# A change to a kernel

A Trainium2 kernel in raw Bass. Each change is traced through the code before it is run; then its result is given, and at the end why.

## The inputs

From the reference program:

~~~python
kernel_name = 'mk_gps_d2_gnn_r16_e8c618'
~~~

The reference program's inputs, by name, type and shape:

~~~text
x: float32 [3125, 256]
src: int32 [100000]
dst: int32 [100000]
edge_type_64: int32 [100000]
edge_weight: float32 [100000]
edge_weight_n2: float32 [100000]
L0_gnn_query_emb: float32 [256]
L0_gnn_Wq: float32 [256, 256]
L0_gnn_bq: float32 [256]
L0_gnn_Wk: float32 [256, 256]
L0_gnn_bk: float32 [256]
L0_gnn_Wv: float32 [256, 256]
L0_gnn_bv: float32 [256]
L0_gnn_rel_w: float32 [64, 64]
L0_gnn_Wo: float32 [256, 256]
L0_gnn_bo: float32 [256]
L0_gnn_gamma: float32 [256]
L0_gnn_beta: float32 [256]
L0_mix_Wq: float32 [4, 256, 256]
L0_mix_Wk: float32 [4, 256, 256]
L0_mix_Wv: float32 [4, 256, 256]
L0_mix_Wo: float32 [4, 256, 256]
L0_mix_bo: float32 [4, 256]
L0_mix_ln1_g: float32 [4, 256]
L0_mix_ln1_b: float32 [4, 256]
L0_mix_W1: float32 [4, 256, 1024]
L0_mix_b1: float32 [4, 1024]
L0_mix_W2: float32 [4, 1024, 256]
L0_mix_b2: float32 [4, 256]
L0_mix_ln2_g: float32 [4, 256]
L0_mix_ln2_b: float32 [4, 256]
L0_ffn_gate_w: float32 [256, 16]
L0_ffn_gate_b: float32 [16]
L0_ffn_w1: float32 [16, 256, 512]
L0_ffn_w2: float32 [16, 256, 512]
L0_ffn_w3: float32 [16, 512, 256]
L1_gnn_gamma: float32 [256]
L1_gnn_beta: float32 [256]
L1_gnn_W_in: float32 [256, 256]
L1_gnn_b_in: float32 [256]
L1_gnn_W_out: float32 [256, 256]
L1_gnn_b_out: float32 [256]
L1_gnn_W_x2i: float32 [512, 512]
L1_gnn_b_x2i: float32 [512]
L1_gnn_W_h2h: float32 [256, 512]
L1_mix_Wqkv: float32 [1536, 256]
L1_mix_Wout: float32 [256, 512]
L1_mix_bout: float32 [256]
L1_ffn_attention_mask: float32 [8, 1, 1, 256]
L1_ffn_wr: float32 [256, 1]
L1_ffn_br: float32 [1]
L1_ffn_w1: float32 [256, 1024]
L1_ffn_b1: float32 [1024]
L1_ffn_w2: float32 [1024, 256]
L1_ffn_b2: float32 [256]
~~~

## The kernel

This version passes the check below. Parts that the changes do not touch are left out, as marked.

~~~python
import struct
import concourse.bass as bass
from concourse import mybir
from contextlib import ExitStack
F32 = mybir.dt.float32
BF16 = mybir.dt.bfloat16
I32 = mybir.dt.int32
ALU = mybir.AluOpType
ACT = mybir.ActivationFunctionType
AX = mybir.AxisListType
ds = bass.ds
N = 3125
D = 256
P = 128
NT = -(-N // P)
TAIL = N - (NT - 1) * P
NU = 4
E = 100000
EP = P
EW = E // EP
EU = -(-E // EP)
EC = -(-EU // 8) * 8
# ... lines 23 to 26 left out
UB = 8
BESIDE = (32, 154, 172, 76)
FRONTS = (tuple(range(0, NT, 2)), tuple(range(12, NT)), (5, 7, 9, 10, 11, 13, 15, 16, 17, 19, 21, 23, 24), tuple(t for t in range(4, NT) if t % 6 != 4))
BACKS = ((3, 3, 3, 3, 2), (3, 3, 3, 3, 2), (3, 3, 3, 3, 2), ())
# ... lines 31 to 40 stand in the diff
RB = 220
SR = RB // 2
MT = 8
NP = NT * P
CELLS = NP * NP
BARE = (4095 << 6) | (1 << 30)
FAR = struct.unpack("<f", struct.pack("<I", 0x7F03FFC0))[0]
# ... lines 48 to 53 stand in the diff
def need(eng, sem, value):
    if not isinstance(value, int) or value > 0:
        eng.wait_ge(sem, value)
# ... lines 57 to 65 left out
def at(t):
    return ds(t, 1)
class LinAtt:
    LH, LD = 8, 64
# ... lines 70 to 73 left out
        sb = lambda name, shape, dt=F32: k.sb(c, "l_" + name, shape, dt)
# ... lines 75 to 102 left out
    def mask(self, pool):
        LD, v = self.LD, self.heads(self.bd[:, :])
        pool.affine_select(out=v, in_=self.heads(self.k.ones[:, :]), compare_op=ALU.is_ge, fill=0.0,
                           base=0, pattern=[[-LD, P // LD], [0, LD]], channel_multiplier=1)
        pool.drain()
        pool.affine_select(out=v, in_=v, compare_op=ALU.is_ge, fill=0.0,
                           base=LD - 1, pattern=[[LD, P // LD], [0, LD]], channel_multiplier=-1).then_inc(self.s_bd, 1)
# ... lines 110 to 124 left out
    def spread(self, dve, j):
        LH, LD = self.LH, self.LD
# ... lines 127 to 254 left out
class Kernel:
# ... lines 256 to 258 left out
        self.sems, self.live = None, []
    def sb(self, ctx, name, shape, dt=F32):
        return ctx.enter_context(self.nc.sbuf_tensor(name, shape, dt))
# ... lines 262 to 269 left out
    def stage(self, build, *args):
        with ExitStack() as self.sems:
            self.live = []
            build(*args)
            with self.nc.Block() as block:
                @block.gpsimd
                def _(pool):
                    for s in self.live:
                        pool.sem_clear(s)
    def dram(self, name, shape, dt=F32):
        return self.nc.dram_tensor(name, shape, dt, kind="Internal").ap()
    def constants(self):
# ... lines 282 to 292 left out
        with scratch, nc.Block() as block:
            @block.gpsimd
            def _(pool):
# ... lines 296 to 300 left out
                pool.affine_select(out=identf[:, :], in_=identf[:, :], compare_op=ALU.not_equal, fill=1.0,
                                   base=0, pattern=[[-1, P]], channel_multiplier=1).then_inc(c_set, 1)
                pool.affine_select(out=lower[:, :], in_=ones[:, :], compare_op=ALU.is_gt, fill=0.0,
                                   base=0, pattern=[[1, P]], channel_multiplier=-1)
# ... lines 305 to 331 left out
    def open_up(self):
        nc, a, XN, RES = self.nc, self.a, self.XN, self.RES
        n = self.sem
        x_in, x_st, x_sd, x_xn, x_set, z_tail = (n(f"x_{x}") for x in ("in", "st", "sd", "xn", "set", "z"))
        s_in, s_pin, s_io, s_cp, s_ior = (n(f"q_{x}") for x in ("in", "pin", "io", "cp", "ior"))
        s_oh, s_hs, s_cnt, s_hd = (n(f"q_{x}") for x in ("oh", "hs", "cnt", "hd"))
        s_p0, s_w1, s_p1, s_bo, s_own, s_pad = (n(f"q_{x}") for x in ("p0", "w1", "p1", "bo", "own", "pad"))
        s_cf, s_ct, s_cr, s_cd, s_park, s_rec = (n(f"q_{x}") for x in ("cf", "ct", "cr", "cd", "park", "rec"))
        HC, HL, HH = 28, 64, N // 64 + 1
        NB = EC // (2 * HC)
        K, SG, SP = self.KEYS, self.SG, self.SP
        with ExitStack() as c:
            sb = lambda name, shape, dt=F32: self.sb(c, "q_" + name, shape, dt)
            X, st = sb("x", [P, NT, D]), sb("stats", [P, NT, 6])
# ... lines 346 to 355 left out
            CNT, FOLD = sb("cnt", [P, 2 * NT]), sb("fold", [P, 2, P])
# ... lines 357 to 362 left out
            with nc.Block() as block:
# ... lines 364 to 373 left out
                def _(pool):
# ... lines 375 to 380 left out
                    pool.affine_select(out=v, in_=self.ones[:, :].rearrange("p (h d) -> p h d", d=32), compare_op=ALU.is_ge, fill=0.0,
                                       base=0, pattern=[[-32, P // 32], [0, 32]], channel_multiplier=1)
                    pool.drain()
                    pool.affine_select(out=v, in_=v, compare_op=ALU.is_ge, fill=0.0,
                                       base=31, pattern=[[32, P // 32], [0, 32]], channel_multiplier=-1)
# ... lines 386 to 398 left out
                def _(dve):
# ... lines 400 to 420 left out
                    live = lambda x: x[0:EP, 0:EC]
# ... lines 422 to 464 left out
                    for j in range(2):
                        rows = slice(j * HL, j * HL + HL)
# ... lines 467 to 493 left out
                def _(act):
# ... lines 495 to 510 left out
                    for h in range(2):
# ... lines 512 to 520 left out
                        for q in range(4 * h, min(4 * h + 4, -(-EC // P))):
                            rows = min(P, EC - q * P)
# ... lines 523 to 532 left out
                def _(pe):
                    pe.wait_ge(s_cf, 1)
                    for q in range(-(-EC // P)):
                        rows = min(P, EC - q * P)
# ... lines 537 to 547 left out
                    halves = CNT[:, :].rearrange("p (t w) -> p w t", w=2)
# ... lines 549 to 577 left out
    def sort_on_dve(self, dve):
        g, halves = 0, 0
# ... lines 580 to 607 left out
        g, halves = 0, 0
# ... lines 609 to 630 left out
        g, halves = 0, 0
# ... lines 632 to 666 left out
        rows = NP // FILL
# ... lines 668 to 675 left out
        s_tr, s_tt, s_mm = (self.sem(f"p_{x}") for x in ("tr", "tt", "mm"))
        s_kv, s_vq = self.sem("p_kv"), self.sem("p_vq")
        s_out = [self.sem(f"p_out{i}") for i in range(2)]
        s_in, s_lin, s_st, s_sf, s_rt, s_half, s_re, s_th, s_tp = (self.sem(f"k_{x}") for x in ("in", "lin", "st", "sf", "rt", "half", "re", "th", "tp"))
# ... lines 680 to 844 left out
        s_set, s_rel, s_oh, s_q, s_k, s_sc, s_d, s_ex, s_va, s_vw, s_a, s_ev = (n(f"a_{x}") for x in (
            "set", "rel", "oh", "q", "k", "sc", "d", "ex", "va", "vw", "a", "ev"))
# ... lines 847 to 849 left out
        s_got, s_out = self.soft_sems("a_got", UB), self.soft_sems("a_out", AU)
# ... lines 851 to 1076 left out
    def att_nodes(self):
        nc = self.nc
        MROW, ACC, NDR = self.MROW, self.ACC, self.NDR
# ... lines 1080 to 1082 left out
        s_oh, s_sc, s_pv, s_acc = (n(f"n_{x}") for x in ("oh", "sc", "pv", "acc"))
        s_xn = n("n_xn")
        s_ld = [n(f"n_ld{i}") for i in range(2)]
        HW = HEADS * (HD + 1)
        NR, PACE, LEAD = SW // ROW, 62, 4
        with ExitStack() as c:
            sb = lambda name, shape, dt=F32: self.sb(c, "n_" + name, shape, dt)
            AR, oh = sb("AR", [P, 2, UB, HW]), sb("oh", [P, UB, P])
            MT, SCN = sb("MT", [P, HEADS, NR]), sb("SCN", [P, 2, HEADS, NR])
# ... lines 1092 to 1300 left out
    def att_out(self):
        nc, a = self.nc, self.a
        ACC, XN, RES = self.ACC, self.XN, self.RES
# ... lines 1304 to 1306 left out
        s_x, s_xr, s_in, s_row, s_tr, s_tt, s_mm, s_g, s_st, s_sd = (n(f"o_{x}") for x in ("x", "xr", "in", "row", "tr", "tt", "mm", "g", "st", "sd"))
        s_rd, s_own = n("o_rd"), n("o_own")
        s_vs = [n(f"o_vs{g}") for g in range(NT // 5)]
        with ExitStack() as c:
            sb = lambda name, shape, dt=F32: self.sb(c, "o_" + name, shape, dt)
            pb = lambda name, shape, dt=F32: self.pb(c, "o_" + name, shape, dt)
            X, VS = sb("X", [P, NT, D]), sb("VS", [P, NT, D])
            W, gamma = sb("W", [P, 2, D]), sb("gamma", [P, D])
            none, rden = sb("none", [P, NT, HEADS]), sb("rden", [P, NT, HEADS])
            row, rowT = sb("rows", [P, 2, D]), sb("rowT", [P, 2, 2, P])
# ... lines 1317 to 1320 left out
            with nc.Block() as block:
                @block.sync
                def _(sp):
                    sp.dma_start(W[:, :, :], a["L0_gnn_Wo"].rearrange("(c p) f -> p c f", p=P)).then_inc(s_in, 16)
                    sp.dma_start(gamma[:, :], a["L0_gnn_gamma"].partition_broadcast(P)).then_inc(s_in, 16)
                    for g in range(NT // 5):
                        part = slice(g * 5, g * 5 + 5)
# ... lines 1328 to 1339 left out
                def _(dve):
# ... lines 1341 to 1346 left out
                    def step(i, u):
                        on, t, r = tile(i, u, 0, NU, NT)
                        if on:
# ... lines 1350 to 1353 left out
                            bare = none[:, at(t), :].squeeze(1).bitcast(I32).unsqueeze(2).to_broadcast([P, HEADS, HD])
# ... lines 1355 to 1430 left out
    def mix0(self):
# ... lines 1432 to 1442 left out
        with ExitStack() as c:
            sb = lambda name, shape, dt=F32: self.sb(c, "m_" + name, shape, dt)
            pb = lambda name, shape, dt=F32: self.pb(c, "m_" + name, shape, dt)
            Wqkv, Wo, brow, st, bd = self.Wqkv, self.Wo, self.brow, self.rst, self.bd
            g1, b1, g2, b2, bf = (self.cols[:, x:x + k] for x, k in ((0, 2), (2, 2), (4, 2), (6, 2), (8, FC)))
            mean, rstd = sb("mean", [P, NT]), sb("rstd", [P, NT])
            row, rowT = sb("rows", [P, 2, D]), sb("rowT", [P, 2, 2, P])
# ... lines 1450 to 1458 left out
            G = QK[:, 0:10, :].rearrange("p t c -> p (t c)").rearrange("p (f n) -> p f n", f=FC)
            hT = QK[:, 10:15, :].rearrange("p t c -> p (t c)")[:, 0:2 * GT * P].rearrange("p (c n) -> p c n", c=2)
            frow = QK[:, 15:18, :].rearrange("p t c -> p (t c)")[:, 0:GT * D].rearrange("p (j d) -> p j d", j=GT)
            crow, same, place = sb("crow", [EP, 2, MT, EP]), sb("same", [EP, 2, 2, MT, EP], BF16), sb("place", [EP, 2, MT])
# ... lines 1463 to 1472 left out
            for layer in range(LAYERS):
# ... lines 1474 to 1479 left out
                base = sum(len(FRONTS[x]) + sum(BACKS[x]) for x in range(layer))
# ... lines 1481 to 1487 left out
                def compare_cells(dve, m):
# ... lines 1489 to 1492 left out
                    for w in range(2):
                        other = self.CELL[:, edges(m)].rearrange("p (q w) -> p q w", w=2)[:, :, 1 - w]
# ... lines 1495 to 1518 left out
                with nc.Block() as block:
                    @block.gpsimd
                    def _(pool):
                        def place(count):
# ... lines 1523 to 1557 left out
                    FRONT, BACK = 16 * 6 * (layer + 1), 16 * 5 * (layer + 1)
                    @block.vector
                    def _(dve):
# ... lines 1561 to 1568 left out
                        def step(i, u):
# ... lines 1570 to 1577 left out
                            if on:
# ... lines 1579 to 1583 left out
                                rows = slice(0, TAIL if t == NT - 1 else P)
# ... lines 1585 to 1646 left out
                        def rows(g):
# ... lines 1648 to 1748 left out
                    def _(pe):
# ... lines 1750 to 1779 left out
                        def step(i, u):
                            on, t, r = tile(i, u, 0, NU, NT)
                            if on:
# ... lines 1783 to 1787 left out
                                rows = slice(0, TAIL if final else P)
# ... lines 1789 to 1857 left out
    def norm_rows(self, dve, mean, rstd, s_st, s_sd, s_xn):
        self.finish_stats(dve, self.rst, mean, rstd, NT).then_inc(s_st, 1)
        dve.wait_ge(s_sd, 1)
        dve.reciprocal(rstd, rstd)
        dve.drain()
        for t in range(NT):
            dve.tensor_scalar(self.XN[:, t, :], self.RES[:, t, :], mean[:, t:t + 1], rstd[:, t:t + 1], ALU.subtract, ALU.mult).then_inc(s_xn, 1)
    def root(self, act, rstd, s_st, s_sd):
        act.wait_ge(s_st, 1)
        act.activation(rstd, rstd, ACT.Sqrt, bias=self.eps[:, :]).then_inc(s_sd, 1)
    def load_expert(self, eng, t, e, part):
        r, a = t % 4, self.a
        if part:
            eng.dma_start(self.W3[:, r, :, :], a["L0_ffn_w3"][at(e), :, :].squeeze(0).rearrange("(c p) f -> p c f", p=P)).then_inc(self.s_w3[r], 16)
        else:
            eng.dma_start(self.W1[:, r, :, :], a["L0_ffn_w1"][at(e), :, :].squeeze(0).rearrange("(c p) f -> p c f", p=P)).then_inc(self.s_w[r], 16)
            eng.dma_start(self.W2[:, r, :, :], a["L0_ffn_w2"][at(e), :, :].squeeze(0).rearrange("(c p) f -> p c f", p=P)).then_inc(self.s_w[r], 16)
    def route(self, ctx, xs_tab):
        nc, a, XN = self.nc, self.a, self.XN
        n = self.sem
        self.XTILE = XTILE = self.sb(ctx, "XTILE", [1, XT], I32)
        self.IDX, self.TOKEN = (self.sb(ctx, x, [P, XT], I32) for x in ("IDX", "TOKEN"))
        self.MINE = self.sb(ctx, "MINE", [P, XT])
# ... lines 1881 to 1888 stand in the diff
            pb = lambda name, shape, dt=F32: self.pb(c, "r_" + name, shape, dt)
            gw, gb = sb("gw", [P, 2, NX]), sb("gb", [P, NX])
            rowT = sb("rowT", [P, 2, 2, P])
            mean, rstd = sb("mean", [P, NT]), sb("rstd", [P, NT])
            LG, TMP, FIRST = sb("LG", [P, NT, NX]), sb("TMP", [P, NT, NX]), sb("FIRST", [P, NT, NX])
            OH1, OH2, OH = sb("OH1", [P, NT, NX]), sb("OH2", [P, NT, NX]), sb("OH", [P, NT, NX])
            m1, m2, ix, sf = (sb(x, [P, NT]) for x in ("m1", "m2", "ix", "sf"))
            TOT, CUM = sb("TOT", [P, NX, NT]), sb("CUM", [P, NX, NT])
# ... lines 1897 to 1903 stand in the diff
            pt = [pb(f"pt{b}", [P, 2, P]) for b in range(2)]
            pl = [pb(f"pl{b}", [P, NX]) for b in range(2)]
            ppf, ptot = pb("ppf", [P, NT, NX]), pb("ptot", [P, NT, NX])
            pid = pb("pid", [P, 512])
# ... lines 1908 to 1910 left out
            with nc.Block() as block:
                @block.sync
# ... lines 1913 to 1919 stand in the diff
                        sp.wait_ge(s_xn, g * 5 + 5)
                        sp.dma_start(slots[:, part, 0:D], XN[:, part, :]).then_inc(s_park, 16)
                    regs = [sp.alloc_register(f"r_x{j}") for j in range(4)]
                    sp.wait_ge(s_xt, 1)
                    sp.load(regs, XTILE[0:1, 0:4])
                    first = [sp.snap(g, min_val=0, max_val=NX - 1) for g in regs]
                    for part in range(2):
                        for t in range(4):
# ... lines 1928 to 1943 stand in the diff
                    def step(i, u):
                        on, t, r = tile(i, u, 0, NU, NT)
                        if on:
                            dve.wait_ge(s_mm, t + 1)
                            dve.tensor_tensor(LG[:, at(t), :], pl[r % 2][:, :], gb[:, :], ALU.add).then_inc(s_lg, 1)
                    steps(dve, NT, NU, 0, step)
                    dve.drain()
                    for m, oh in ((m1, OH1), (m2, OH2)):
                        dve.tensor_reduce(m[:, :], LG[:, :, :], AX.X, ALU.max)
                        dve.drain()
                        dve.tensor_tensor(TMP[:, :, :], LG[:, :, :], wide(m[:, :]), ALU.is_lt)
# ... lines 1955 to 1965 left out
                    dve.tensor_tensor(m2[:, :], m2[:, :], m1[:, :], ALU.subtract).then_inc(s_d, 1)
                    dve.tensor_tensor(OH[:, :, :], OH1[:, :, :], OH2[:, :, :], ALU.add).then_inc(s_oh, 1)
                    dve.wait_ge(s_e, 1)
# ... lines 1969 to 1993 left out
                    for e in range(1, NX):
                        dve.scalar_tensor_tensor(out=xt[:, :], in0=self.iota_t[0:1, 0:XT], scalar=tb[0:1, e:e + 1], in1=xt[:, :], op0=ALU.is_ge, op1=ALU.add)
                        dve.drain()
                    dve.tensor_copy(XTILE[:, :], xt[:, :]).then_inc(s_xt, 1)
                    dve.tensor_scalar(tb[:, :], tb[:, :], float(P), None, ALU.mult)
# ... lines 1999 to 2002 left out
                    for j, oh in enumerate((OH1, OH2)):
                        dve.tensor_tensor(FIRST[:, :, :], TMP[:, :, :], oh[:, :, :], ALU.mult)
# ... lines 2005 to 2011 stand in the diff
                    dve.drain()
                    dve.tensor_copy(SLI[:, :, :], SLF[:, :, :])
# ... lines 2014 to 2020 left out
                    for q in range(2 * NT // CW):
                        part = slice(q * CW, q * CW + CW)
                        over = lambda x, w: flat(x)[:, part].unsqueeze(2).to_broadcast([P, CW, w])
                        dve.tensor_tensor(OT[:, part, :], self.iota_t[:, 0:XT].unsqueeze(1).to_broadcast([P, CW, XT]), over(HIGH, XT), ALU.is_equal)
                        dve.tensor_tensor(OL[:, part, :], self.iota_t[:, :].unsqueeze(1).to_broadcast([P, CW, P]), over(LOW7, P), ALU.is_equal)
# ... lines 2026 to 2035 stand in the diff
                    def step(i, u):
                        on, t, r = tile(i, u, 0, NU, NT)
                        if on:
                            act.wait_ge(s_tr, t + 1)
                            need(act, s_mm, t - 1)
                            act.activation(rowT[:, r % 2, :, :], pt[r % 2][:, :, :], ACT.Copy).then_inc(s_tt, 1)
                    steps(act, NT, NU, 0, step)
                    act.wait_ge(s_d, 1)
                    act.activation(m2[:, :], m2[:, :], ACT.Exp).then_inc(s_e, 1)
                @block.tensor
                def _(pe):
                    pe.wait_ge(s_in, 32)
                    def step(i, u):
                        on, t, r = tile(i, u, 0, NU, NT)
                        if on:
                            b = r % 2
                            pe.wait_ge(s_xn, t + 1)
                            need(pe, s_tt, t - 1)
                            pe.transpose(pt[b][:, 0, :], XN[:, t, 0:P], self.identf[:, :])
                            pe.transpose(pt[b][:, 1, :], XN[:, t, P:], self.identf[:, :]).then_inc(s_tr, 1)
                        on, t, r = tile(i, u, 1, NU, NT)
                        if on:
                            b = r % 2
                            pe.wait_ge(s_tt, t + 1)
# ... lines 2060 to 2062 left out
                            last.then_inc(s_mm, 1)
                    steps(pe, NT, NU, 1, step)
                    pe.wait_ge(s_oh, 1)
                    pe.matmul(ppf[:, :, :], self.lower[:, :], OH[:, :, :], start=True, stop=True)
                    pe.matmul(ptot[:, :, :], self.ones[:, :], OH[:, :, :], start=True, stop=True).then_inc(s_pf, 1)
                    for q in range(2 * NT // CW):
                        pe.wait_ge(s_one, q + 1)
                        for x in range(q * CW, q * CW + CW):
                            last = pe.matmul(pid[:, 0:XT], OL[:, x, :], OT[:, x, :], start=x == 0, stop=x == 2 * NT - 1)
# ... lines 2072 to 2093 stand in the diff
            pt = pb("pt", [P, 2, P])
            ph1, ph2 = [pb(f"ph1{b}", [P, HX]) for b in range(2)], [pb(f"ph2{b}", [P, HX]) for b in range(2)]
            pht = pb("pht", [P, HC, P])
            py = [pb(f"py{b}", [P, D]) for b in range(2)]
            with nc.Block() as block:
                @block.sync
                def _(sp):
                    regs = [sp.alloc_register(f"e_x{j}") for j in range(XU)]
                    ex = [None]
                    def step(i, u):
                        if u % XU == 0 and 0 < i < XT // XU:
                            sp.load(regs, XTILE[0:1, ds(i * XU, XU)])
                            ex[0] = [sp.snap(g, min_val=0, max_val=NX - 1) for g in regs]
                        on, t, r = tile(i, u, 0, XU, XT)
                        if on and t >= XU:
                            e = ex[0][r]
                            need(sp, s_h, t - 3)
                            self.load_expert(sp, t, e, 0)
                            need(sp, s_y, t - 3)
                            self.load_expert(sp, t, e, 1)
                    steps(sp, XT, XU, 0, step)
                @block.gpsimd
# ... lines 2116 to 2123 stand in the diff
                        pool.indirect_dma_start(XS[:, t % XR, :], None, xs_tab, bass.IndirectOffsetOnAxis(self.IDX[:, at(t)], 0)).then_inc(s_x[t % XR], 16)
                        if t >= BACK:
                            give(t - BACK)
# ... lines 2127 to 2133 stand in the diff
                        on, t, r = tile(i, u, 0, XU, XT)
                        if on:
                            b = r % 2
                            dve.wait_ge(s_sl, t + 1)
                            need(dve, s_htr, t - 1)
                            dve.tensor_tensor(hid[:, b, :], sl[:, b, :], ph2[b][:, :], ALU.mult).then_inc(s_hid, 1)
# ... lines 2140 to 2153 stand in the diff
                def _(act):
                    def step(i, u):
                        on, t, r = tile(i, u, 0, XU, XT)
                        if on:
                            act.wait_ge(s_tr, t + 1)
                            need(act, s_h, t - 1)
                            act.activation(xT[:, r % 2, :, :], pt[:, :, :], ACT.Copy).then_inc(s_tt, 1)
                        on, t, r = tile(i, u, 1, XU, XT)
                        if on:
                            act.wait_ge(s_h, t + 1)
                            need(act, s_hid, t - 1)
                            act.activation(sl[:, r % 2, :], ph1[r % 2][:, :], ACT.Silu).then_inc(s_sl, 1)
                        on, t, r = tile(i, u, 2, XU, XT)
                        if on:
                            act.wait_ge(s_htr, t + 1)
                            need(act, s_y, t - 1)
                            act.activation(hidT[:, r % 2, :, :], pht[:, :, :], ACT.Copy).then_inc(s_ht, 1)
                    steps(act, XT, XU, 2, step)
                @block.tensor
                def _(pe):
                    def step(i, u):
                        on, t, r = tile(i, u, 0, XU, XT)
                        if on:
                            pe.wait_ge(s_x[t % XR], 16 * (t // XR + 1))
                            need(pe, s_tt, t)
                            pe.transpose(pt[:, 0, :], XS[:, t % XR, 0:P], self.identf[:, :])
                            pe.transpose(pt[:, 1, :], XS[:, t % XR, P:D], self.identf[:, :]).then_inc(s_tr, 1)
                        on, t, r = tile(i, u, 1, XU, XT)
                        if on:
                            b = r % 2
                            pe.wait_ge(s_tt, t + 1)
                            pe.wait_ge(s_w[r], i * 32 + 32 * (1 + (u - 1) // XU))
# ... lines 2186 to 2189 left out
                            last.then_inc(s_h, 1)
                        on, t, r = tile(i, u, 2, XU, XT)
                        if on:
                            pe.wait_ge(s_hid, t + 1)
                            need(pe, s_ht, t)
                            for f in range(HC):
                                last = pe.transpose(pht[:, f, :], hid[:, r % 2, f * P:(f + 1) * P], self.identf[:, :])
                            last.then_inc(s_htr, 1)
                        on, t, r = tile(i, u, 3, XU, XT)
                        if on:
                            b = r % 2
                            pe.wait_ge(s_ht, t + 1)
                            pe.wait_ge(s_w3[r], i * 16 + 16 * (1 + (u - 3) // XU))
                            need(pe, s_ys, t - 1)
                            for f in range(HC):
# ... lines 2205 to 2216 stand in the diff
            sb = lambda name, shape, dt=F32: self.sb(c, "b_" + name, shape, dt)
            pb = lambda name, shape, dt=F32: self.pb(c, "b_" + name, shape, dt)
            room = AIN[:, :, :].rearrange("p t d -> p (t d)")
# ... lines 2220 to 2225 left out
            psum, pvar, pcol = pb("psum", [P, D]), pb("pvar", [P, D]), pb("pcol", [P, 4])
            pp = [pb(f"pp{b}", [P, 2 * D]) for b in range(4)]
            half = lambda co: slice(co * P, (co + 1) * P)
# ... lines 2229 to 2237 stand in the diff
                    for j, x in enumerate(("gamma", "beta")):
                        sp.dma_start(vec[:, j, :], a[f"L1_gnn_{x}"].partition_broadcast(P)).then_inc(s_in, 16)
                    for j, x in enumerate(("in", "out")):
# ... lines 2241 to 2246 stand in the diff
                @block.gpsimd
                def _(pool):
                    self.place_pairs(pool, EU - self.placed)
                    self.wait_pairs(pool)
                    pool.sem_inc(s_land, 1)
                    self.add_tables(pool, 0, 0, self.RES)
                @block.vector
                def _(dve):
# ... lines 2255 to 2264 stand in the diff
                    dve.wait_ge(s_in, 96)
                    dve.tensor_copy(bz[:, :, :, P - 1], bcol[:, :, :]).then_inc(s_bz, 1)
                    dve.wait_ge(s_sum, 1)
                    dve.tensor_scalar(mean[:, :], psum[:, :], 1.0 / N, None, ALU.mult)
                    dve.drain()
                    for t in range(NT):
                        dve.tensor_tensor(HB[:, t, :], XN[:, t, :], mean[:, :], ALU.subtract).then_inc(s_cen, 1)
# ... lines 2272 to 2274 left out
                    dve.wait_ge(s_sd, 1)
# ... lines 2276 to 2311 left out
                def _(pe):
# ... lines 2313 to 2318 left out
                    for t in range(NT):
                        rows = slice(0, TAIL if t == NT - 1 else P)
# ... lines 2321 to 2323 left out
                    for t in range(NT):
                        rows = slice(0, TAIL if t == NT - 1 else P)
# ... lines 2326 to 2365 left out
    def pair_sums(self, HB, AIN, AOUT):
        nc, RES, XN = self.nc, self.RES, self.XN
        n = self.sem
        s_in, s_add, s_tr, s_ev, s_om, s_ao = (n(f"w_{x}") for x in ("in", "add", "tr", "ev", "om", "ao"))
# ... lines 2370 to 2373 left out
        with ExitStack() as c:
# ... lines 2375 to 2387 left out
            with nc.Block() as block:
# ... lines 2389 to 2438 left out
                def _(pe):
                    def strip(t, j, b):
                        X = strips[b].rearrange("p (d c) -> p d c", c=2)
                        pe.wait_ge(s_sum, t * 4 + 4)
                        for v in range(32):
# ... lines 2444 to 2452 left out
                            if v < NT:
                                last = pe.matmul(pin[r][:, v % 2, :], X[:, v * P:(v + 1) * P, 0], XN[:, at(t), :].squeeze(1), start=True, stop=True)
                                if v % 2 or v == NT - 1:
                                    last.then_inc(s_in, 1)
# ... lines 2457 to 2466 left out
    def gates(self, HB, AIN, AOUT):
        nc, a, XN, RES, G = self.nc, self.a, self.XN, self.RES, self.G
        n = self.sem
        s_hb, s_ta, s_tb, s_ea, s_eb, s_mx, s_mm, s_gt, s_dn = (n(f"g_{x}") for x in ("hb", "ta", "tb", "ea", "eb", "mx", "mm", "gt", "dn"))
        CH = 5
        s_res = [n(f"g_res{i}") for i in range(NT // CH)]
        with ExitStack() as c:
# ... lines 2474 to 2478 left out
            pg = [pb(f"pg{b}", [P, 2, D]) for b in range(2)]
            pm = [pb(f"pm{b}", [P, D]) for b in range(2)]
# ... lines 2481 to 2487 stand in the diff
                    sp.dma_start(self.W2[:, :, :], a["L1_ffn_w2"].rearrange("(c p) f -> p c f", p=P)).then_inc(self.s_ffn, 16)
                    sp.dma_start(self.bf[:, :], a["L1_ffn_b1"].rearrange("(c p) -> p c", p=P)).then_inc(self.s_ffn, 16)
                    sp.dma_start(self.br[:, :], a["L1_ffn_br"].partition_broadcast(P)).then_inc(self.s_ffn, 16)
                @block.gpsimd
                def _(pool):
# ... lines 2493 to 2495 left out
                    for t in range(NT + 1):
# ... lines 2497 to 2499 left out
                        if t:
                            pool.tensor_tensor(HB[:, t - 1, 0:D - 1], HB[:, t - 1, 0:D - 1], self.TROW[:, 0:D - 1], ALU.add)
                            pool.tensor_copy(HB[:, t - 1, D - 1:], HC[:, t - 1:t]).then_inc(s_hb, 1)
                @block.vector
                def _(dve):
                    for t in range(NT + 1):
# ... lines 2506 to 2509 left out
                        if t:
                            e, b = t - 1, (t - 1) % 2
                            dve.wait_ge(s_res[e // CH], 16)
# ... lines 2513 to 2566 left out
    def last_ffn(self, w_tab, out):
        nc, a, XN, RES = self.nc, self.a, self.XN, self.RES
# ... lines 2569 to 2572 left out
        s_nst, s_nsd, s_xn = (n(f"f_{x}") for x in ("nst", "nsd", "xn"))
        s_tr, s_tt, s_u, s_gel, s_y, s_yr, s_yb, s_res, s_out = (n(f"f_{x}") for x in ("tr", "tt", "u", "gel", "y", "yr", "yb", "res", "out"))
        s_wr, s_bw, s_w, s_st, s_ld, s_gm, s_gt, s_g1, s_gb, s_cd, s_pf = (n(f"k_{x}") for x in ("wr", "bw", "w", "st", "ld", "gm", "gt", "g1", "gb", "cd", "pf"))
        W1, W2, bf, br = self.W1, self.W2, self.bf, self.br
        live = lambda t: TAIL if t == NT - 1 else P
        wide = lambda g, h: GH - (NT * P - N) if (g, h) == (NG - 1, 1) else GH
        with ExitStack() as c:
# ... lines 2580 to 2588 left out
            gs, cand, pre, cum, left = sb("gs", [P, 1]), sb("cand", [P, NT]), sb("pre", [P, NT]), sb("cum", [P, NT]), sb("left", [P, 1])
# ... lines 2590 to 2593 left out
            with nc.Block() as block:
# ... lines 2595 to 2610 left out
                def _(pool):
                    pool.wait_ge(s_bw, 16)
                    for t in range(NT):
                        rows = slice(0, live(t))
# ... lines 2615 to 2617 left out
                def _(dve):
# ... lines 2619 to 2669 left out
                    for t in range(NT):
                        rows = slice(0, live(t))
# ... lines 2672 to 2675 left out
                def _(act):
                    self.root(act, rstd[:, :], s_nst, s_nsd)
                    def step(i, u):
# ... lines 2679 to 2685 left out
                        if on:
                            for j in range(GT):
                                act.wait_ge(s_y, gy * GT + (j + 1))
                                rows = slice(0, live(gy * GT + j))
# ... lines 2690 to 2698 left out
                def _(pe):
# ... lines 2700 to 2711 left out
                    def step(i, u):
                        on, g, _ = tile(i, u, 0, 1, NG)
                        if on:
                            for j in range(GT):
# ... lines 2716 to 2719 left out
                                pe.transpose(pt[j % 2][:, 1, :], XN[:, t, P:], self.identf[:, :]).then_inc(s_tr, 1)
                        on, gy, _ = tile(i, u, 1, 1, NG)
                        if on:
                            pe.wait_ge(s_gel, (gy + 1) * (2 * FC))
                            for j in range(GT):
# ... lines 2725 to 2729 left out
                                last.then_inc(s_y, 1)
                        on, g, _ = tile(i, u, 0, 1, NG)
                        if on:
                            pe.wait_ge(s_tt, (g + 1) * GT)
# ... lines 2734 to 2744 left out
    def run(self, out):
        a = self.a
        self.kv_tab, self.row_tab = self.dram("kv_tab", [NP, 2 * D]), self.dram("row_tab", [RB * P, HEADS * (HD + 1)])
# ... lines 2748 to 2754 stand in the diff
        table = ExitStack()
        RECS = self.sb(table, "REC", [P, NP // 4, 8], BF16)
        self.REC, self.FARC = RECS[:, 0:EC, :], self.sb(table, "FARC", [EP, EC])
# ... lines 2758 to 2761 left out
        with ExitStack() as rows:
            self.KEYS = self.sb(rows, "KEYS", [P, 2, SW])
# ... lines 2764 to 2768 left out
            with ExitStack() as cells:
# ... lines 2770 to 2776 left out
                self.stage(self.open_up)
                self.stage(self.mix0)
            with ExitStack() as att:
                self.QS = self.sb(att, "QS", [P, NT, 3, D], BF16)
                self.stage(self.project)
                with ExitStack() as best:
                    self.stage(self.att_rows, best)
# ... lines 2784 to 2793 stand in the diff
        self.s_ffn = self.soft_sems("f_in", 1)[0]
        with ExitStack() as l1:
            HB = self.sb(l1, "HB", [P, NT, D])
# ... lines 2797 to 2803 stand in the diff
        self.stage(self.last_ffn, w_tab, out)
        ffn.close()
        table.close()
def build(nc, a, out):
    k = Kernel(nc, a)
    with k.ctx, nc.allow_non_contiguous_dma(reason="small vectors, one element per partition"):
# ... lines 2810 to 2825 left out
~~~

## The check

Each version is built for the chip and then run in the instruction-level simulator with its race detector on. The run must end, and the outputs must be finite and agree with the reference within bounds. A version can fail by a data race, a semaphore race, a deadlock, NaN or inf, wrong values, a read of memory that it has not written, or a refusal by the build. The simulator fills memory that was never written with NaN and refuses most reads of bytes that still belong to an earlier tile.

## Change 1, to the kernel above

~~~diff
--- before.py
+++ after.py
@@ -31,10 +31,10 @@
 ALONE = 40
 NODES = 184
 LAST = 14
-NZ = 500
-FILL = 16
-EARLY = 6
-LATE = 4
+NZ = 640
+FILL = 25
+EARLY = 9
+LATE = 6
 TOP, LOW = SW.bit_length() - 1, P.bit_length() - 1
 SORTING = (0, 1, 2)
 SLOTS = (0, 2, 4, 6, 8, 10, 12, 14, 15)
@@ -48,6 +48,7 @@
 LEAST = -1e20
 HEADS, HD, NREL = 4, 64, 64
 NX, HX, PICK = 16, 512, 2
+XW = D + 16
 XT = (PICK * N + NX * (P - 1)) // P
 BIG = 1e30
 EPS = 1e-5
@@ -1881,8 +1882,8 @@
         self.W1, self.W2 = (self.sb(ctx, f"e_W{x}", [P, 4, 2, HX]) for x in (1, 2))
         self.W3 = self.sb(ctx, "e_W3", [P, 4, HX // P, D])
         self.s_w, self.s_w3 = self.soft_sems("e_w", 4), self.soft_sems("e_v", 4)
-        s_in, s_st, s_sd, s_xn, s_tr, s_tt, s_mm, s_lg, s_d, s_e, s_oh, s_pf, s_xt, s_one, s_id, s_io, s_park, s_meta, s_res = (n(f"r_{x}") for x in (
-            "in", "st", "sd", "xn", "tr", "tt", "mm", "lg", "d", "e", "oh", "pf", "xt", "one", "id", "io", "park", "meta", "res"))
+        s_in, s_st, s_sd, s_xn, s_tr, s_tt, s_mm, s_lg, s_d, s_e, s_oh, s_pf, s_xt, s_one, s_id, s_io, s_park, s_meta = (n(f"r_{x}") for x in (
+            "in", "st", "sd", "xn", "tr", "tt", "mm", "lg", "d", "e", "oh", "pf", "xt", "one", "id", "io", "park", "meta"))
         CW = 10
         with ExitStack() as c:
             sb = lambda name, shape, dt=F32: self.sb(c, "r_" + name, shape, dt)
@@ -1897,7 +1898,8 @@
             te, ti, tb = sb("te", [P, NX]), sb("ti", [P, NX], I32), sb("tb", [P, NX])
             xt = sb("xt", [1, XT])
             TOK, TOKF, inside = sb("tok", [P, NT], I32), sb("tokf", [P, 2, NT]), sb("inside", [P, 1])
-            DUMP, dump, MINE, META, bare = sb("DUMP", [P, 1], I32), sb("dump", [P, 1]), sb("MINE", [P, XT], I32), sb("META", [P, NT, 4]), sb("bare", [P, XT])
+            MINE, META = sb("MINE", [P, XT], I32), sb("META", [P, NT, XW - D])
+            bare, other = sb("bare", [P, XT]), sb("other", [P, XT])
             SLF, LOW7, HIGH = sb("slf", [P, 2, NT]), sb("low7", [P, 2, NT]), sb("high", [P, 2, NT])
             SLI, LOI, HII = (sb(x, [P, 2, NT], I32) for x in ("sli", "loi", "hii"))
             OL, OT = sb("OL", [P, 2 * NT, P]), sb("OT", [P, 2 * NT, XT])
@@ -1913,7 +1915,6 @@
                 def _(sp):
                     sp.dma_start(gw[:, :, :], a["L0_ffn_gate_w"].rearrange("(c p) f -> p c f", p=P)).then_inc(s_in, 16)
                     sp.dma_start(gb[:, :], a["L0_ffn_gate_b"].partition_broadcast(P)).then_inc(s_in, 16)
-                    sp.dma_start(self.res_tab[0:NP, :].rearrange("(t p) d -> p t d", p=P), self.RES[:, :, :]).then_inc(s_res, 16)
                     slots = xs_tab.rearrange("(t p) d -> p t d", p=P)
                     for g in range(NT // 5):
                         part = slice(g * 5, g * 5 + 5)
@@ -1928,16 +1929,15 @@
                             self.load_expert(sp, t, first[t], part)
                     sp.wait_ge(s_meta, 1)
                     sp.dma_start(slots[:, :, D:], META[:, :, :]).then_inc(s_park, 16)
-                    sp.wait_ge(s_res, 16)
                     sp.wait_ge(s_park, 16 * (NT // 5 + 1))
                 @block.vector
                 def _(dve):
                     dve.memset(xt[:, :], 0.0)
                     dve.tensor_scalar(inside[:, :], self.lower[:, TAIL:TAIL + 1], -1.0, None, ALU.add)
-                    dve.wait_ge(s_io, 3)
+                    dve.wait_ge(s_io, 2)
                     for j in range(2):
-                        dve.tensor_copy(TOKF[:, j, :], TOK[:, :])
-                    dve.tensor_copy(dump[:, :], DUMP[:, :])
+                        dve.tensor_scalar(TOKF[:, j, :], TOK[:, :], float(j * NP + 1), None, ALU.add)
+                    dve.memset(META[:, :, 4:], 0.0)
                     dve.tensor_copy(self.MINE[:, :], MINE[:, :])
                     self.norm_rows(dve, mean[:, :], rstd[:, :], s_st, s_sd, s_xn)
                     dve.wait_ge(s_in, 32)
@@ -2005,7 +2005,7 @@
                         dve.drain()
                         dve.tensor_reduce(SLF[:, j, :], FIRST[:, :, :], AX.X, ALU.add)
                         dve.drain()
-                        last = dve.tensor_copy(META[:, :, j], SLF[:, j, :])
+                        last = dve.tensor_scalar(META[:, :, j], SLF[:, j, :], 2.0 * NP + 1.0, None, ALU.add)
                     last.then_inc(s_meta, 1)
                     dve.drain()
                     dve.tensor_scalar(SLF[:, :, NT - 1], SLF[:, :, NT - 1], self.lower[:, TAIL:TAIL + 1], inside[:, :], ALU.mult, ALU.add)
@@ -2026,10 +2026,13 @@
                         dve.drain()
                         dve.tensor_tensor(OT[:, part, :], OT[:, part, :], over(TOKF, XT), ALU.mult).then_inc(s_one, 1)
                     dve.wait_ge(s_id, 1)
-                    dve.tensor_scalar(self.IDX[:, :], pid[:, 0:XT], -1.0, 0.0, ALU.add, ALU.max)
-                    dve.tensor_scalar(bare[:, :], pid[:, 0:XT], 0.5, dump[:, :], ALU.is_lt, ALU.mult)
-                    dve.drain()
+                    dve.tensor_scalar(other[:, :], pid[:, 0:XT], NP + 0.5, -float(NP), ALU.is_gt, ALU.mult)
+                    dve.scalar_tensor_tensor(out=bare[:, :], in0=pid[:, 0:XT], scalar=0.5, in1=self.MINE[:, :], op0=ALU.is_lt, op1=ALU.mult)
+                    dve.drain()
+                    dve.tensor_tensor(other[:, :], other[:, :], pid[:, 0:XT], ALU.add)
                     dve.scalar_tensor_tensor(out=self.TOKEN[:, :], in0=pid[:, 0:XT], scalar=-1.0, in1=bare[:, :], op0=ALU.add, op1=ALU.add)
+                    dve.drain()
+                    dve.tensor_scalar(self.IDX[:, :], other[:, :], -1.0, 0.0, ALU.add, ALU.max)
                 @block.scalar
                 def _(act):
                     self.root(act, rstd[:, :], s_st, s_sd)
@@ -2072,22 +2075,22 @@
                     last.then_inc(s_id, 1)
                 @block.gpsimd
                 def _(pool):
-                    pool.iota(TOK[:, :], pattern=[[P, NT]], base=1, channel_multiplier=1).then_inc(s_io, 1)
-                    pool.iota(DUMP[:, :], pattern=[[0, 1]], base=NP + 1, channel_multiplier=1).then_inc(s_io, 1)
-                    pool.iota(MINE[:, :], pattern=[[P, XT]], base=0, channel_multiplier=1).then_inc(s_io, 1)
+                    pool.iota(TOK[:, :], pattern=[[P, NT]], base=0, channel_multiplier=1).then_inc(s_io, 1)
+                    pool.iota(MINE[:, :], pattern=[[P, XT]], base=2 * NP + 1, channel_multiplier=1).then_inc(s_io, 1)
                     self.place_pairs(pool, 40)
-    def experts(self, xs_tab):
+    def experts(self, xs_tab, ys_tab):
         nc, a, XTILE = self.nc, self.a, self.XTILE
         n = self.sem
         HC = HX // P
         s_x, s_w, s_w3 = self.soft_sems("e_x", 8), self.s_w, self.s_w3
-        s_tr, s_tt, s_h, s_sl, s_hid, s_htr, s_ht, s_y, s_ys, s_gs, s_add = (n(f"e_{x}") for x in ("tr", "tt", "h", "sl", "hid", "htr", "ht", "y", "ys", "gs", "add"))
-        XU, XR, YR, BACK = 4, 8, 4, 10
+        XU, XR, YR, BACK = 4, 8, 4, 11
+        s_out = [n(f"e_out{i}") for i in range(YR)]
+        s_tr, s_tt, s_h, s_sl, s_hid, s_htr, s_ht, s_y, s_ys, s_gs = (n(f"e_{x}") for x in ("tr", "tt", "h", "sl", "hid", "htr", "ht", "y", "ys", "gs"))
         LEFT = EU - self.placed - LAST
         with ExitStack() as c:
             sb = lambda name, shape, dt=F32: self.sb(c, "e_" + name, shape, dt)
             pb = lambda name, shape, dt=F32: self.pb(c, "e_" + name, shape, dt)
-            XS, xT = sb("XS", [P, XR, D + 4]), sb("xT", [P, 2, 2, P])
+            XS, xT = sb("XS", [P, XR, XW]), sb("xT", [P, 2, 2, P])
             hit, gate = sb("hit", [P, XU, 2]), sb("gate", [P, XU])
             W1, W2, W3 = self.W1, self.W2, self.W3
             sl, hid, hidT, ys = sb("sl", [P, 2, HX]), sb("hid", [P, 2, HX]), sb("hidT", [P, 2, HC, P]), sb("ys", [P, YR, D])
@@ -2116,8 +2119,7 @@
                 def _(pool):
                     def give(t):
                         pool.wait_ge(s_ys, t + 1)
-                        need(pool, s_add, 16 * t)
-                        pool.indirect_dma_start(self.res_tab, bass.IndirectOffsetOnAxis(self.TOKEN[:, at(t)], 0), ys[:, t % YR, :], None, compute_op=ALU.add).then_inc(s_add, 16)
+                        pool.indirect_dma_start(ys_tab, bass.IndirectOffsetOnAxis(self.TOKEN[:, at(t)], 0), ys[:, t % YR, :], None).then_inc(s_out[t % YR], 16)
                     for t in range(XT):
                         need(pool, s_tr, t - XR + 1)
                         need(pool, s_gs, t - XR + 1)
@@ -2127,7 +2129,8 @@
                         self.place_pairs(pool, LEFT * (t + 1) // XT - LEFT * t // XT)
                     for t in range(XT - BACK, XT):
                         give(t)
-                    pool.wait_ge(s_add, 16 * XT)
+                    for r in range(YR):
+                        pool.wait_ge(s_out[r], 16 * len(range(r, XT, YR)))
                 @block.vector
                 def _(dve):
                     def step(i, u):
@@ -2140,14 +2143,14 @@
                             dve.wait_ge(s_x[t % XR], 16 * (t // XR + 1))
                             dve.tensor_tensor(hit[:, r, :], XS[:, t % XR, D:D + 2], self.MINE[:, at(t)].to_broadcast([P, 2]), ALU.is_equal)
                             dve.drain()
-                            dve.tensor_tensor(hit[:, r, :], hit[:, r, :], XS[:, t % XR, D + 2:], ALU.mult).then_inc(s_gs, 1)
+                            dve.tensor_tensor(hit[:, r, :], hit[:, r, :], XS[:, t % XR, D + 2:D + 4], ALU.mult).then_inc(s_gs, 1)
                             dve.drain()
                             dve.tensor_tensor(gate[:, at(r)], hit[:, r, 0:1], hit[:, r, 1:2], ALU.add)
                         on, t, r = tile(i, u, 3, XU, XT)
                         if on:
                             b = r % 2
                             dve.wait_ge(s_y, t + 1)
-                            need(dve, s_add, 16 * (t - YR + 1))
+                            need(dve, s_out[t % YR], 16 * (t // YR))
                             dve.tensor_scalar(ys[:, t % YR, :], py[b][:, :], gate[:, at(r)], None, ALU.mult).then_inc(s_ys, 1)
                     steps(dve, XT, XU, 3, step)
                 @block.scalar
@@ -2205,12 +2208,12 @@
                                 last = pe.matmul(py[b][:, :], hidT[:, b, f, :], W3[:, r, f, :], start=f == 0, stop=f == HC - 1)
                             last.then_inc(s_y, 1)
                     steps(pe, XT, XU, 3, step)
-    def batch_norm(self, HB, AIN):
+    def batch_norm(self, HB, AIN, AOUT, ys_tab):
         nc, a, XN = self.nc, self.a, self.XN
         n = self.sem
         s_w, s_in, s_st, s_rt, s_xn, s_sum, s_cen, s_sqr, s_sq, s_var, s_sd, s_row, s_col, s_q, s_p, s_pr, s_g, s_ge, s_bz = (n(f"b_{x}") for x in (
             "w", "in", "st", "rt", "xn", "sum", "cen", "sqr", "sq", "var", "sd", "row", "col", "q", "p", "pr", "g", "ge", "bz"))
-        s_land, s_res = n("b_land"), [n(f"b_res{g}") for g in range(NT // 5)]
+        s_park, s_land, s_all, s_ys = n("b_park"), n("b_land"), n("b_all"), [n(f"b_ys{g}") for g in range(NT // 5)]
         self.s_whole, self.s_part, self.s_sum = self.soft_sems("w_x", 2), self.soft_sems("w_c", 2), self.soft_sems("w_sum", 1)[0]
         G, SROW, TROW, XC = self.G, self.SROW, self.TROW, self.XC
         with ExitStack() as c:
@@ -2229,9 +2232,11 @@
             with nc.Block() as block:
                 @block.sync
                 def _(sp):
+                    halves = ys_tab[0:2 * NP, :].rearrange("(j t p) d -> p j t d", j=2, p=P)
                     for g in range(NT // 5):
                         part = slice(g * 5, g * 5 + 5)
-                        sp.dma_start(self.RES[:, part, :], self.res_tab[0:NP, :].rearrange("(t p) d -> p t d", p=P)[:, part, :]).then_inc(s_res[g], 16)
+                        for j, place in enumerate((HB, AOUT)):
+                            sp.dma_start(place[:, part, :], halves[:, j, part, :]).then_inc(s_ys[g], 16)
                     for j, x in enumerate(("in", "out")):
                         sp.dma_start(WT[:, :, j, :], a[f"L1_gnn_W_{x}T"].rearrange("(c p) f -> p c f", p=P)).then_inc(s_w, 16)
                     sp.dma_start(WX[:, :, :], a["L1_gnn_W_x2i"].rearrange("(c p) f -> p c f", p=P)).then_inc(s_w, 16)
@@ -2241,6 +2246,11 @@
                         sp.dma_start(bcol[:, j, :], a[f"L1_gnn_b_{x}"].rearrange("(c p) -> p c", p=P)).then_inc(s_in, 16)
                     sp.dma_start(WH[:, :, :], a["L1_gnn_W_h2h"].rearrange("(c p) f -> p c f", p=P)).then_inc(s_in, 16)
                     sp.dma_start(bx[:, :], a["L1_gnn_b_x2i"].partition_broadcast(1)).then_inc(s_in, 16)
+                    for g in range(NT // 5):
+                        part = slice(g * 5, g * 5 + 5)
+                        sp.wait_ge(s_all, g + 1)
+                        sp.dma_start(self.res_tab.rearrange("(t p) d -> p t d", p=P)[:, part, :], self.RES[:, part, :]).then_inc(s_park, 16)
+                    sp.wait_ge(s_park, 16 * (NT // 5))
                     sp.wait_ge(s_xn, NT)
                     sp.wait_ge(s_land, 1)
                     self.load_strip(sp, 0, self.RES)
@@ -2255,10 +2265,17 @@
                     dve.memset(bz[:, :, :, :], 0.0)
                     dve.memset(last_one[:, :], 0.0)
                     dve.memset(Q[:, :, :], 0.0)
-                    for t in range(NT):
-                        if t % 5 == 0:
-                            dve.wait_ge(s_res[t // 5], 16)
-                        dve.bn_stats(self.rst[:, t, :], self.RES[:, t, :])
+                    live = lambda t: TAIL if t == NT - 1 else P
+                    for g in range(NT // 5):
+                        dve.wait_ge(s_ys[g], 32)
+                        for place in (HB, AOUT):
+                            for t in range(g * 5, g * 5 + 5):
+                                rows = slice(0, live(t))
+                                last = dve.tensor_tensor(self.RES[rows, t, :], self.RES[rows, t, :], place[rows, t, :], ALU.add)
+                            dve.drain()
+                        last.then_inc(s_all, 1)
+                        for t in range(g * 5, g * 5 + 5):
+                            dve.bn_stats(self.rst[:, t, :], self.RES[:, t, :])
                     dve.drain()
                     self.norm_rows(dve, rmean[:, :], rstd[:, :], s_st, s_rt, s_xn)
                     dve.memset(last_one[:, P - 1:], 1.0)
@@ -2481,7 +2498,7 @@
             with nc.Block() as block:
                 @block.sync
                 def _(sp):
-                    res = self.res_tab[0:NP, :].rearrange("(t p) d -> p t d", p=P)
+                    res = self.res_tab.rearrange("(t p) d -> p t d", p=P)
                     for i in range(NT // CH):
                         sp.dma_start(RES[:, i * CH:(i + 1) * CH, :], res[:, i * CH:(i + 1) * CH, :]).then_inc(s_res[i], 16)
                     sp.dma_start(self.W1[:, :, :], a["L1_ffn_w1"].rearrange("(c p) f -> p c f", p=P)).then_inc(self.s_ffn, 16)
@@ -2748,7 +2765,7 @@
         self.ty_tab, self.dl_tab = self.dram("ty_tab", [P * SW], BF16), self.dram("dl_tab", [P * SW // ROW], BF16)
         self.pairs, self.cell_tab = [self.dram(f"pairs{h}", [CELLS + EP * EC, 2]) for h in range(2)], self.dram("cell_tab", [EC, EP])
         self.xn_tab = self.dram("xn_tab", [NP, D])
-        self.res_tab = self.dram("res_tab", [NP + P, D])
+        self.res_tab = self.dram("res_tab", [NP, D])
         self.stage(self.constants)
         self.XN = self.sb(self.ctx, "XN", [P, NT, D])
         self.RES, self.rst = self.sb(self.ctx, "RES", [P, NT, D]), self.sb(self.ctx, "rst", [P, NT, 6])
@@ -2784,10 +2801,10 @@
                     self.ACC = self.QS[:, :, :, :].rearrange("p t j d -> p (t j d)").bitcast(F32)[:, 0:NT * HEADS * (HD + 1)].rearrange("p (t d) -> p t d", t=NT)
                     self.stage(self.att_nodes)
                 self.stage(self.att_out)
-        xs_tab = self.dram("xs_tab", [NP, D + 4])
+        xs_tab, ys_tab = self.dram("xs_tab", [NP, XW]), self.dram("ys_tab", [2 * NP + XT * P, D])
         with ExitStack() as moe:
             self.stage(self.route, moe, xs_tab)
-            self.stage(self.experts, xs_tab)
+            self.stage(self.experts, xs_tab, ys_tab)
         ffn = ExitStack()
         self.W1, self.W2 = self.sb(ffn, "f_W1", [P, 2, 1024]), self.sb(ffn, "f_W2", [P, 8, D])
         self.bf, self.br = self.sb(ffn, "f_bf", [P, 8]), self.sb(ffn, "f_br", [P, 1])
@@ -2797,7 +2814,7 @@
             AIN, AOUT = self.sb(l1, "AIN", [P, NT, D]), self.sb(l1, "AOUT", [P, NT, D])
             self.M2, self.G = self.sb(l1, "M2", [P, 2, D]), self.sb(l1, "G", [P, 6, 2 * D])
             self.SROW, self.TROW, self.XC = self.sb(l1, "SROW", [P, D]), self.sb(l1, "TROW", [P, D]), self.sb(l1, "XC", [P, NT])
-            self.stage(self.batch_norm, HB, AIN)
+            self.stage(self.batch_norm, HB, AIN, AOUT, ys_tab)
             self.stage(self.pair_sums, HB, AIN, AOUT)
             self.stage(self.gates, HB, AIN, AOUT)
         w_tab = self.dram("w_tab", [NT * P])
~~~

### Trace

**1. Hunks in order.**
- Constants: NZ 500→640, FILL 16→25, EARLY 6→9, LATE 4→6; XW = 272.
- route: `s_res` and the DUMP tiles go, `other` comes. META is [P, 25, 16] and `s_io` is awaited at 2. TOKF, META, `bare`, TOKEN, IDX and the iotas are renumbered. The RES store is removed.
- experts: scatter-add into `res_tab` becomes a plain scatter into `ys_tab`. `s_out[4]` replaces `s_add`, BACK 10→11, XS rows are 272 wide.
- batch_norm: two halves of `ys_tab` load into HB and AOUT (`s_ys`), DVE adds them to RES (`s_all`), sync stores RES (`s_park`).
- gates and run: `res_tab` [3200, 256], `xs_tab` [3200, 272], `ys_tab` [2*NP + XT*P, D].

**2. Sizes.** NT = 25, TAIL = 53, NP = 3200. XT = (6250 + 2032)//128 = 64. `ys_tab` has 6400 + 8192 = 14592 rows.

**3. Fill constants.** `rows = NP // FILL` goes from 200 to 128, exactly. If a block is rows × 3200 × 2 values, it held 10000 per partition (20 × 500) and now holds 6400 (10 × 640), so both divide. The lines that use NZ, EARLY and LATE are left out; 9 + 6 is below 25 as 6 + 4 was below 16.

**4. Do token numbers decode?** TOK has base 0; `float(j * NP + 1)` gives n+1 for j=0 and n+3201 for j=1. The pid values are 1..3125, 3201..6325, or 0 for an empty slot. `other` is -3200 above 3200.5, then pid is added, then -1 and max 0: n for both halves, 0 when empty. For pid=3201: 1, then 0; for 6325: 3125, then 3124. TOKEN is pid-1 for live slots. For an empty slot, `bare` = MINE = 6401 + slot, so TOKEN = 6400 + slot, at most 14591: the last row. Every value is exact in fp32.

**5. Hazards on these DVE lines.** `other` is written, `bare` follows, then a drain; `other` += pid and TOKEN (reading `bare`) follow, then a drain, then IDX. Each read-after-write has a drain between. Each instruction has one PSUM input, pid; `self.MINE` was written from the iota many drains earlier. `dve.wait_ge(s_io, 2)` matches two iota increments.

**6. Does the gate still match?** `META[:, :, j]` = slot + 6401, and MINE = slot + 6401. `hit` compares `D:D+2` with MINE and multiplies by `D + 2:D + 4`, two columns each, as needed now that the row is wider. An empty slot gathers token 0, whose two slots differ from the empty one, so gate = 0. Columns 4..15 come from `dve.memset(META[:, :, 4:], 0.0)` ahead of `s_meta`. The writer of columns 2..3 is left out and unchanged. The xs_tab row is 256 + 16 = 272 wide, equal to an XS slot.

**7. Are scatter targets unique?** Live rows are distinct by (j, n), empty rows by slot. No two scatters name the same row, so removing the wait between successive scatters leaves no DRAM overlap. This also removes the accumulate hazard.

**8. The ys ring.** `give(t)` waits `s_ys >= t+1` and increments `s_out[t % 4]`. DVE for tile 4 waits `s_out[0] >= 16`, give(0). Tile 5 waits `s_out[1] >= 16`. Tile 63 waits `s_out[3] >= 240`, the fifteen earlier gives 3..59. Give(t) cannot be issued before tile t is written, so no later DMA can fill this count; the Trainium skill's DMA page asks for one semaphore per in-flight slot, and that holds. The end waits are 16·16 = 256 for each r, all 64 scatters.

**9. Can BACK = 11 deadlock?** Pool at trip t needs `s_gs` and `s_tr` >= t-7, then gathers t and gives t-11. DVE at trip k makes hid(k) and ys(k-3); the latter needs give(k-7), issued at pool trip k+4. That trip needs tile k-4 gated and transposed. The gate stage is the lag-0 stage that also makes hid, so its lag is 0; tile k-4 was then gated at trip k-4. It was transposed before hid(k). The wait closes: k=20 needs give(13) at pool trip 24, which needs tile 16. For give(t-11), ys(t-11) falls at DVE trip t-8, needing XS up to t-8, already gathered. With t=11: give(0) needs DVE trip 3. For the tail, gives 53..63 come after gather 63; ys(63) needs give(59), already issued in that loop. No cycle.

**10. RES kept in SBUF.** RES was stored in route and reloaded in batch_norm; now it must survive. Route's printed lines only read RES, and experts does not name it. The body of `place_pairs` is left out. RES is allocated on `self.ctx`, so its bytes are not released. No printed overwrite is found.

**11. batch_norm loads.** Each `s_ys[g]` receives two DMAs, 32, and `dve.wait_ge(s_ys[g], 32)` needs both in full. The experts stage has awaited every scatter. AOUT is allocated in `l1` before this stage; the printed scratch `room` is on AIN. HB is next written by `XN[:, t, :]` minus mean, after all adds and drains on DVE.

**12. Rows never written.** Rows 3125..3199 and 6325..6399 of `ys_tab` get no scatter, yet the halves load reads them, putting NaN into partitions 53..127 of tile 24. Does it reach arithmetic? `rows = slice(0, live(t))` gives 0:53 at t=24, so RES padding keeps its earlier values. HB's padding is overwritten by the centring line over all partitions. AOUT's padding held nothing written before this change. What remains is the bare DMA copy of unwritten DRAM, which moves NaN without computing on it.

**13. Add, statistics, park.** HB add, drain, AOUT add, drain, bn_stats: each dependent RES access is fenced. `last` is the AOUT add of tile 5g+4, so `s_all` follows the group's adds in the strict FIFO. Sync waits `g + 1` for g=0..4, final 5. It then stores and waits `s_park` 80 before `s_xn`, `s_land` and `load_strip(sp, 0, self.RES)`. RES is therefore not overwritten while being read for the store. DVE writes no RES after the adds. All printed loads but `load_strip` precede the new sync waits, and `s_all` depends only on `s_ys`, issued first, so no cycle. Gates reads `res_tab` in a later stage, all 3200 rows stored.

**14. Removed waits and space.** `s_res` disappears with its DMAs in both stages; `s_add` has no remaining printed use. XS grows 384 B, META 1200 B and `other` adds 256 B per partition. Route's big tiles sum near 180 KB against about 208 KiB. Semaphores grow by a few per stage.

**15. Weighing.** Indices, ring counts and RES lifetime agree. The riskiest new access is the load of unwritten padding rows of `ys_tab`; `rows = slice(0, live(t))` closes the arithmetic side. Next are the unseen fill schedule and the unseen body of `place_pairs`. No printed line leads to a failure, so a pass is expected.

Verdict before the run: it passes the check (chance of passing: 81 in 100).

### Result

The version produced NaN or inf.

~~~text
NonfiniteError: ys_tab has 19200 nan elements, 11.71875%
~~~

## Trying a fix

Step 12 named the unwritten rows of `ys_tab` but wrongly cleared their load as harmless. 19200 NaN elements are 75 rows of 256, and 11.71875% makes the access 163840 elements, one [128, 5, 256] load. That is `halves[:, j, part, :]` at g=4: tile 24 of a half has 53 token rows, so rows 3125..3199, or 6325..6399 for j=1, received no scatter. The change set this off by loading whole halves into HB and AOUT. The message refuses the DMA's source, before any addition. A repair has to read only written rows and keep `s_ys` exact. Clearing the padding in DRAM would also serve, but needs extra stores and a wait; DVE never adds those rows, so bounding the loads is smaller. The reload of `res_tab` in gates reads rows that were all stored.

~~~diff
--- before.py
+++ after.py
@@ -2235,7 +2235,9 @@
                     halves = ys_tab[0:2 * NP, :].rearrange("(j t p) d -> p j t d", j=2, p=P)
                     for g in range(NT // 5):
-                        part = slice(g * 5, g * 5 + 5)
+                        part = slice(g * 5, min(g * 5 + 5, NT - 1))
                         for j, place in enumerate((HB, AOUT)):
                             sp.dma_start(place[:, part, :], halves[:, j, part, :]).then_inc(s_ys[g], 16)
+                    for j, place in enumerate((HB, AOUT)):
+                        sp.dma_start(place[0:TAIL, NT - 1, :], halves[0:TAIL, j, NT - 1, :]).then_inc(s_ys[NT // 5 - 1], 16)
                     for j, x in enumerate(("in", "out")):
                         sp.dma_start(WT[:, :, j, :], a[f"L1_gnn_W_{x}T"].rearrange("(c p) f -> p c f", p=P)).then_inc(s_w, 16)
@@ -2268,5 +2270,5 @@
                     live = lambda t: TAIL if t == NT - 1 else P
                     for g in range(NT // 5):
-                        dve.wait_ge(s_ys[g], 32)
+                        dve.wait_ge(s_ys[g], 64 if g == NT // 5 - 1 else 32)
                         for place in (HB, AOUT):
                             for t in range(g * 5, g * 5 + 5):
~~~

Tiles 0..23 hold only token rows, and tile 24 is now loaded on partitions 0..52, exactly the rows that `live(t)` adds. Both halves are covered. The last semaphore receives four DMAs, 64, and DVE waits for 64; the others keep 32. No tile or semaphore is added. The remaining risk is a fault hidden behind this one: RES changed by a left-out line since route, or a left-out reader of AOUT's padding. Both look unlikely, so a pass is expected. Chance of passing: 88 in 100.

The patched version passed the check.

The run confirms the bounded loads and the wait for 64 on the last semaphore; the patched version was not run on a chip. It cures the fault: rows 3125..3199 and 6325..6399 are no longer read, and no overlap or part of the change is given up. The forecast's concern about left-out users of RES and AOUT was a stated risk, and no failure came of it. Clearing those rows in `ys_tab` stays untested.

## Why change 1 failed

The rule comes from the check: memory never written holds NaN, and a DMA that reads it is reported even though nothing computes on the values. A scatter writes only the rows that its indices name.

On a chip (not run) the old load would only bring stale bytes into padding. The adds use `rows = slice(0, live(t))`, and centring rewrites HB. The AOUT padding receives no value in the repaired stage either, so only the checker objects, as far as printed lines show. The kernel before the change stored all NP rows of RES into `res_tab` before loading them.

The trace in hindsight. Step 12 went wrong. It found the exact rows and then closed on "the bare DMA copy of unwritten DRAM, which moves NaN without computing on it". That assumed the check looks only at arithmetic. The stated check lists "a read of memory that it has not written", and a DMA source is a read. Comparing the rows that TOKEN can name with those that the g = 4 load reads would have settled it before the run.

Step 15 repeated the error: `rows = slice(0, live(t))` limits the adds and leaves the load untouched. Its sentence "No printed line leads to a failure" passes over step 12's own finding. Step 11 checked that every scatter was awaited, but completion of the scatters says nothing about rows that no scatter names.

The "near 180 KB" in step 14 was given without a sum, and its "Semaphores grow by a few per stage" is wrong for route, which loses `s_res` and gains none. Step 5's "Each instruction has one PSUM input, pid" is wrong for the IDX instruction, which reads only `other`; none of these lines reads more than one PSUM tensor, so its conclusion stands. The index arithmetic and the ring counts recount correctly. Step 9's conclusion on BACK = 11 stands, but "needing XS up to t-8" is one short: before ys(t-11) the vector engine makes hid(t-8), whose first matmuls follow the transpose of tile t-7 on the tensor engine. Tile t-7 is also gathered by then.

To carry over. When a fully stored DRAM table is replaced by one filled by indirect scatter, compare the rows the indices can name with every row a later DMA reads, tail padding included. Under this check a plain DMA load counts as a read, so limiting the later arithmetic to live rows does not help.
